# A change to a kernel

A Trainium2 kernel in Tile for eight cores. Each change is traced through the code before it is run; then its result is given, and at the end why.

## The inputs

From the reference program:

~~~python
kernel_name = 'mk_perceiver_d1_seqx_r2_d00bf1'
~~~

The reference program's inputs, by name, type and shape, before any split over the cores:

~~~text
x: bfloat16 [1, 512, 512]
ctx_1024: bfloat16 [1, 8192, 512]
L0_xattn_Wq: bfloat16 [512, 512]
L0_xattn_bq: bfloat16 [512]
L0_xattn_Wk: bfloat16 [512, 512]
L0_xattn_bk: bfloat16 [512]
L0_xattn_Wv: bfloat16 [512, 512]
L0_xattn_bv: bfloat16 [512]
L0_xattn_Wo: bfloat16 [512, 512]
L0_xattn_bo: bfloat16 [512]
L0_attn_W_Q: bfloat16 [512, 512]
L0_attn_W_K: bfloat16 [512, 512]
L0_attn_W_V: bfloat16 [512, 512]
L0_attn_W_O: bfloat16 [512, 512]
L0_attn_q_ln_w: bfloat16 [32]
L0_attn_q_ln_b: bfloat16 [32]
L0_attn_k_ln_w: bfloat16 [32]
L0_attn_k_ln_b: bfloat16 [32]
L0_attn_sparse_W_V: bfloat16 [16, 32, 128]
L0_attn_sparse_W_O: bfloat16 [16, 128, 32]
L0_ffn_Wg: bfloat16 [512, 8]
L0_ffn_W1: bfloat16 [8, 512, 1024]
L0_ffn_b1: bfloat16 [8, 1024]
L0_ffn_W2: bfloat16 [8, 1024, 512]
L0_ffn_b2: bfloat16 [8, 512]
~~~

## The kernel

This version passes the check below. Parts that the changes do not touch are left out, as marked.

~~~python
import concourse.bass as bass
import concourse.tile as tile
from concourse import mybir
from concourse.masks import make_identity
# ... lines 5 to 10 stand in the diff
PSUM = bass.MemoryType.PSUM
GROUPS = [list(range(8))]
ALL = ("core_a", "core_b", "hbm")
def input_shard_spec():
    return {
        "L0_ffn_W1": (ALL, None, None),
# ... lines 17 to 19 left out
def kernel(tc, ins, outs):
# ... lines 21 to 23 left out
    ctx = ins["ctx_1024"]
    pid = nc.sync.partition_id()
    V, S, T, G, SY = nc.vector, nc.scalar, nc.tensor, nc.gpsimd, nc.sync
    from contextlib import ExitStack
    with ExitStack() as st:
        cst = st.enter_context(tc.tile_pool(name="cst", bufs=1))
        wk = st.enter_context(tc.tile_pool(name="wk", bufs=2))
        w1p = st.enter_context(tc.tile_pool(name="w1p", bufs=1))
        pp = st.enter_context(tc.tile_pool(name="pp", bufs=4))
        ps_s = st.enter_context(tc.tile_pool(name="ps_s", bufs=3, space=PSUM))
        ps_o = st.enter_context(tc.tile_pool(name="ps_o", bufs=1, space=PSUM))
        ps_m = st.enter_context(tc.tile_pool(name="ps_m", bufs=1, space=PSUM))
        S.preload_act_table_set("natural_log_exp_and_others")
        def mm(o, l, r, start=True, stop=True, tp=None):
            T.matmul(o, lhsT=l, rhs=r, start=start, stop=stop, tile_position=tp)
        xs = cst.tile([128, 4, 512], BF, name="xs", tag="E")
        WkT = cst.tile([128, 4, 512], BF, name="WkT")
        WqT = cst.tile([128, 4, 512], BF, name="WqT")
# ... lines 42 to 48 stand in the diff
            SY.dma_start_transpose(out=ctxT[:, :, k * 256:(k + 1) * 256],
                                   in_=ctx[0, bass.ds(pid * 1024 + k * 256, 256), :])
        for i in range(4):
            SY.dma_start(out=xs[:, i, :], in_=x[0, i * 128:(i + 1) * 128, :])
        wload(WqT, "L0_xattn_Wq", 0, 1)
        wload(WkT, "L0_xattn_Wk", 0, 1)
        cload(0)
        wload(WvT, "L0_xattn_Wv", 0, 1)
        for k in range(1, 4):
            cload(k)
        for t, n in ((WqT, "q"), (WkT, "k"), (WvT, "v")):
# ... lines 60 to 65 stand in the diff
        make_identity(nc, idb[:])
        eps = cst.tile([128, 1], F32, name="eps")
        G.memset(eps[:], 1e-5)
        tiny = cst.tile([64, 1], F32, name="tiny")
        G.memset(tiny[:], 1e-18)
        rowok = cst.tile([64, 1], BF, name="rowok")
        G.memset(rowok[:], 0.0)
        for b in range(2):
            G.memset(rowok[32 * b:32 * b + 16, :], 1.0)
        def col4(name, dram, eng):
# ... lines 76 to 78 left out
            G.tensor_copy(f[:], t[:])
            return f
        bq = col4("bq", ins["L0_xattn_bq"], S)
        ones = cst.tile([128, 128], BF, name="ones")
        G.memset(ones[:], 1.0)
        bvf = col4("bv", ins["L0_xattn_bv"], G)
        blk = cst.tile([128, 128], BF, name="blk")
# ... lines 86 to 93 stand in the diff
            st6 = wk.tile([n, 6], F32, name=name + "6")
            V.bn_stats(st6[:], xin)
            mv = wk.tile([n, 2], F32, name=name + "mv")
            V.bn_aggr(mv[:], st6[:])
            rs = wk.tile([n, 1], F32, name=name + "rs")
            S.activation(rs[:], mv[:, 1:2], ACT.Ln, bias=eps[:n])
            S.activation(rs[:], rs[:], ACT.Exp, scale=-0.5)
            return mv, rs
        xnT = cst.tile([128, 4, 512], BF, name="xnT", tag="F")
# ... lines 103 to 110 stand in the diff
            p = ps_m.tile([128, 512], F32, name="pm")
# ... lines 112 to 132 stand in the diff
            for c in range(4):
                mm(p[:], WkT[:, c, g * 128:(g + 1) * 128], ctxT[:, c, ks], c == 0, c == 3)
            if eng == "S":
                S.copy(kT[:, g, ks], p[:])
            else:
                V.tensor_copy(kT[:, g, ks], p[:])
        def v_unit(g, lo, hi):
            p = ps_m.tile([128, hi - lo, 128], F32, name="pm")
            for kt in range(lo, hi):
                for c in range(4):
                    mm(p[:, kt - lo, :], ctxT[:, c, kt * 128:(kt + 1) * 128], WvT[:, c, g * 128:(g + 1) * 128], c == 0, c == 3)
            V.tensor_copy(vN[:, g, lo:hi, :], p[:])
        def combine(g):
# ... lines 146 to 161 stand in the diff
                SY.dma_start(out=aff[32 * j:32 * j + 32, i:i + 1], in_=ins[f"L0_attn_{n}"][:].rearrange("(p o) -> p o", o=1))
        afff = cst.tile([128, 4], F32, name="afff")
        G.tensor_scalar(afff[:, 0:2], aff[:, 0:2], SC, 0.0, OP.mult, OP.bypass)
        G.tensor_copy(afff[:, 2:4], aff[:, 2:4])
        swv = cst.tile([128, 16, 128], BF, name="swv")
        for h in range(4):
            SY.dma_start(out=swv[32 * h:32 * h + 32], in_=ins["L0_attn_sparse_W_V"].rearrange("h j k -> j h k"))
        swo = cst.tile([128, 16, 32], BF, name="swo")
        SY.dma_start(out=swo[:], in_=ins["L0_attn_sparse_W_O"].rearrange("h k d -> k h d"))
        wg = cst.tile([128, 4, 8], BF, name="wg")
        SY.dma_start(out=wg[:], in_=ins["L0_ffn_Wg"].rearrange("(c p) e -> p c e", p=128))
        w1 = cst.tile([128, 4, 1024], BF, name="w1")
        SY.dma_start(out=w1[:], in_=ins["L0_ffn_W1"][0].rearrange("(c p) h -> p c h", p=128))
        w2 = cst.tile([128, 8, 512], BF, name="w2")
        SY.dma_start(out=w2[:], in_=ins["L0_ffn_W2"][0].rearrange("(c p) h -> p c h", p=128))
        b1 = cst.tile([128, 8], BF, name="b1")
        SY.dma_start(out=b1[:], in_=ins["L0_ffn_b1"][0].rearrange("(c p) -> p c", p=128))
        b1f = cst.tile([128, 8], F32, name="b1f")
        G.tensor_copy(b1f[:], b1[:])
        b2 = cst.tile([8, 512], BF, name="b2")
        SY.dma_start(out=b2[:], in_=ins["L0_ffn_b2"][:, :])
# ... lines 183 to 214 stand in the diff
            V.tensor_scalar(owT[:, 0:16], p[:], 1.0 / 128, 0.0, OP.mult, OP.bypass)
        def m_unit(r0):
            p = ps_s.tile([64, 2, 512], F32, name="sp")
            for r in (r0, r0 + 1):
                for b in range(2):
                    c, j = divmod(2 * r + b, 4)
# ... lines 221 to 242 stand in the diff
            sps[t] = [ps_s.tile([128, 2, 512], F32, name="sp") for _ in range(2)]
            for j in range(4):
                r0 = 32 * j
                mm(sps[t][j // 2][:, j % 2, :], kT[r0:r0 + 32, g, kt * 128:(kt + 1) * 128], qT[r0:r0 + 32, g, :], tp=(r0, 0))
# ... lines 247 to 253 stand in the diff
                mm(st8["pd"][r0:r0 + 32, :], ones[:, 0:32], src[:, j, :], first, last, tp=(0, r0))
        def values(t):
            g, kt = divmod(t, 8)
            if kt == 0:
                st8["po"] = ps_o.tile([128, 512], F32, name="po")
# ... lines 259 to 273 stand in the diff
                    S.copy(snd[:, g, :, 64:128], sv)
                else:
# ... lines 276 to 284 stand in the diff
        for t in range(32):
# ... lines 286 to 297 stand in the diff
        mm(xb[:], ones[0:1, 0:64], bor[0:1, :], False, False)
        for c in range(4):
# ... lines 300 to 335 stand in the diff
            p2 = ps_s.tile([128, 2, 512], F32, name="sp")
            pq = p2[:, 0, 0:256]
            for g in range(4):
                for c in range(4):
                    mm(pq[:, g * 64:(g + 1) * 64], wT[:, i, c, g * 128:(g + 1) * 128], x1T[:, c, :], c == 0, c == 3)
            sq = wk.tile([128, 256], BF, name="sq")
            S.activation(sq[:], pq, ACT.Square)
            return pq, p2[:, 1, 0:256], sq
        def head_norm2(i, pq, pv, sq):
            mm(pv, blk[:], sq[:])
            S.activation(rstd[:, i], pv, ACT.Ln, bias=eps[:])
            S.activation(rstd[:, i], rstd[:, i], ACT.Exp, scale=-0.5)
            o = qk[:, i].rearrange("p g t -> p (g t)")
# ... lines 349 to 376 stand in the diff
                    for g in range(4):
                        for j2 in range(2):
                            j = 2 * hp + j2
                            js = slice(32 * j, 32 * j + 32)
                            o = t2 * 256 + g * 64
                            mm(sp[:, j2, o:o + 64], kE[js, g].rearrange("p r t -> p (r t)")[:, 2 * tp + t2::4], qk[js, 0, g, :], tp=(32 * j, 0))
                Pv = P2[tp][:].rearrange("p t (g j) q -> p j (t g) q", j=4)[:, 2 * hp:2 * hp + 2]
                S.activation(Pv, sp[:].rearrange("p j (x q) -> p j x q", q=64), ACT.Exp)
        def ztile(t):
            P = P2[t // 2][:, t % 2]
            for h in range(16):
# ... lines 388 to 409 stand in the diff
        V.bn_stats(st6[:], z[:])
# ... lines 411 to 417 stand in the diff
            S.activation(junk2[:], z[:], ACT.Sign, bias=nB[:, i:i + 1], accum_out=sB[:, i:i + 1])
            V.tensor_scalar(junk[:], z[:], tA[:, i:i + 1], 0.0, OP.is_ge, OP.add, accum_out=cA[:, i:i + 1])
            V.tensor_scalar(D[:, i:i + 1], sd[:], width, 0.0, OP.mult, OP.bypass)
            V.scalar_tensor_tensor(u[:], sB[:, i:i + 1], -0.5, cA[:, i:i + 1], OP.mult, OP.add)
            V.tensor_scalar(u[:], u[:], 256.0, floor, OP.subtract, OP.max)
            V.reciprocal(r[:], u[:])
# ... lines 424 to 482 stand in the diff
        m8 = wk.tile([64, 8], F32, name="m8")
        V.max(m8[:], lg[:])
        nm1 = wk.tile([64, 1], F32, name="nm1")
        V.tensor_scalar(nm1[:], m8[:, 0:1], -1.0, 0.0, OP.mult, OP.bypass)
        gt = wk.tile([64, 8], F32, name="gt")
        S.activation(gt[:], lg[:], ACT.Exp, bias=nm1[:])
        mk = wk.tile([64, 8], F32, name="mk")
        V.tensor_scalar(mk[:], lg[:], m8[:, 1:2], 0.0, OP.is_ge, OP.bypass)
# ... lines 491 to 502 left out
        def gate_T():
            pt = ps_m.tile([128, 5, 64], BF, name="pm")
            for i in range(4):
                T.transpose(pt[:, i, :], gsel[:, i].rearrange("t e a -> t (e a)"), idb[:64, :64])
            T.transpose(pt[0:8, 4, :], gw[:], idb[:64, :64])
            V.tensor_copy(gS[:], pt[:, 0:4, :])
# ... lines 509 to 517 stand in the diff
            p = p.rearrange("p (r i a) -> p r i a", r=8, i=4)
            if m % 2:
                V.tensor_scalar(ho, p, b1f[:, m:m + 1], 0.0, OP.add, OP.max)
            else:
                S.activation(ho, p, ACT.Relu, bias=b1f[:, m:m + 1])
            if m == 3:
                gate_T()
            if m == 6:
                xb = resume(*x2c)
                mm(xb[:], gT[:], b2[:], False, False)
# ... lines 528 to 536 stand in the diff
                S.copy(ys[:, i, 0:256], p[:, 0:256])
                V.tensor_copy(ys[:, i, 256:512], p[:, 256:512])
            elif i % 2:
                V.tensor_copy(ys[:, i, :], p)
            else:
                S.copy(ys[:, i, :], p)
            if i >= 2:
                lo = 0 if i == 2 else 3
                tile_mesh_alltoall_device(tc, yr[:, lo:i + 1].rearrange("p i d -> p (i d)"), ys[:, lo:i + 1].rearrange("p i d -> p (i d)"),
                                          "R (S a) f -> S (R a) f", replica_groups=GROUPS)
# ... lines 547 to 559 stand in the diff
~~~

## The check

Each version is built for the chip and then run in the instruction-level simulator with its race detector on. The run must end, and the outputs must be finite and agree with the reference within bounds. A version can fail by a data race, a semaphore race, a deadlock, NaN or inf, wrong values, a read of memory that it has not written, or a refusal by the build. The simulator fills memory that was never written with NaN and refuses most reads of bytes that still belong to an earlier tile. Tile gives a tile its slot at its first write; tiles of one tag take their slots in the order in which the code first writes them, while other ready work may be reordered; a deadlock over slots is found when the kernel is built.

## Change 1, to the kernel above

~~~diff
--- before.py
+++ after.py
@@ -5,6 +5,7 @@
 from concourse.kernels.custom_comms.mesh import tile_mesh_allgather_device, tile_mesh_alltoall_device
 BF = mybir.dt.bfloat16
 F32 = mybir.dt.float32
+I32 = mybir.dt.int32
 ACT = mybir.ActivationFunctionType
 OP = mybir.AluOpType
 AX = mybir.AxisListType
@@ -42,7 +43,7 @@
         WvT = cst.tile([128, 4, 512], BF, name="WvT")
         WoT = cst.tile([128, 4, 512], BF, name="WoT")
         WOT = cst.tile([128, 4, 512], BF, name="WOT")
-        ctxT = cst.tile([128, 4, 1024], BF, name="ctxT")
+        ctxT = cst.tile([128, 4, 1024], BF, name="ctxT", tag="A")
         def wload(t, n, lo, hi):
             SY.dma_start_transpose(out=t[:, :, lo * 128:hi * 128], in_=ins[n][lo * 128:hi * 128, :])
         def cload(k):
@@ -60,6 +61,9 @@
             wload(t, "L0_xattn_W" + n, 1, 4)
         wload(WoT, "L0_xattn_Wo", 0, 4)
         wload(WOT, "L0_attn_W_O", 0, 4)
+        wT = cst.tile([128, 2, 4, 512], BF, name="wT")
+        for i, n in enumerate(("L0_attn_W_Q", "L0_attn_W_K")):
+            SY.dma_start_transpose(out=wT[:, i], in_=ins[n][:, :])
         idw = cst.tile([128, 512], BF, name="idw")
         V.memset(idw[:], 0.0)
         idb = cst.tile([128, 128], BF, name="idb")
@@ -86,8 +90,6 @@
         G.memset(blk[:], 0.0)
         for b in range(4):
             G.memset(blk[32 * b:32 * b + 32, 32 * b:32 * b + 32], 1.0 / 32)
-        cen = cst.tile([128, 128], BF, name="cen")
-        G.tensor_sub(cen[:], idb[:], blk[:])
         zero = cst.tile([128, 32], BF, name="zero")
         G.memset(zero[:], 0.0)
         def ln_stats(xin, n, name):
@@ -103,8 +105,9 @@
         qT = cst.tile([128, 4, 512], BF, name="qT", tag="C")
         kT = cst.tile([128, 4, 1024], BF, name="kT", tag="D")
         vN = cst.tile([128, 4, 8, 128], BF, name="vN", tag="B")
-        snd = cst.tile([128, 4, 8, 128], BF, name="snd", tag="G")
+        snd = cst.tile([128, 4, 8, 128], BF, name="snd")
         rcv = cst.tile([128, 4, 8, 128], BF, name="rcv")
+        rdall = cst.tile([128, 4, 64], F32, name="rdall")
         aT = cst.tile([128, 4, 64], BF, name="aT")
         SC = 32 ** -0.5
         def warm(n, rhs=None):
@@ -112,21 +115,40 @@
             for _ in range(n):
                 mm(p[:], idw[:, 0:128], idw[:] if rhs is None else rhs)
         def x_tiles():
+            xn = [wk.tile([128, 512], BF, name=f"xn{i % 2}") for i in range(4)]
             warm(7)
-            for i in range(4):
-                mv, rs = ln_stats(xs[:, i, :], 128, "lx")
-                xn = wk.tile([128, 512], BF, name="xn")
-                V.tensor_scalar(xn[:], xs[:, i, :], mv[:, 0:1], rs[:], OP.subtract, OP.mult)
+            sts = {}
+            def apply(i):
+                mv, rs = sts[i]
+                V.tensor_scalar(xn[i][:], xs[:, i, :], mv[:, 0:1], rs[:], OP.subtract, OP.mult)
                 pt = ps_s.tile([128, 4, 128], BF, name="sp")
                 for c in range(4):
-                    T.transpose(pt[:, c, :], xn[:, c * 128:(c + 1) * 128], idb[:])
-                S.copy(xnT[:, :, i * 128:(i + 1) * 128], pt[:])
-                warm(1)
+                    T.transpose(pt[:, c, :], xn[i][:, c * 128:(c + 1) * 128], idb[:])
+                if i < 2:
+                    warm(1)
+                return pt
+            pts = {}
+            sts[0] = ln_stats(xs[:, 0, :], 128, "lx0")
+            sts[1] = ln_stats(xs[:, 1, :], 128, "lx1")
+            pts[0] = apply(0)
+            sts[2] = ln_stats(xs[:, 2, :], 128, "lx2")
+            pts[1] = apply(1)
+            S.copy(xnT[:, :, 0:128], pts[0][:])
+            sts[3] = ln_stats(xs[:, 3, :], 128, "lx3")
+            pts[2] = apply(2)
+            S.copy(xnT[:, :, 128:256], pts[1][:])
+            pts[3] = apply(3)
+            V.tensor_copy(xnT[:, :, 256:384], pts[2][:])
+            S.copy(xnT[:, :, 384:512], pts[3][:])
         def q_unit(g, pool=ps_m, nm="pm"):
             p = pool.tile([128, 512], F32, name=nm)
             for c in range(4):
                 mm(p[:], WqT[:, c, g * 128:(g + 1) * 128], xnT[:, c, :], c == 0, c == 3)
-            V.tensor_scalar(qT[:, g, :], p[:], bq[:, g:g + 1], SC, OP.add, OP.mult)
+            if g == 0:
+                S.activation(qT[:, g, 0:256], p[:, 0:256], ACT.Identity, bias=bq[:, g:g + 1])
+                V.tensor_scalar(qT[:, g, 256:512], p[:, 256:512], bq[:, g:g + 1], 0.0, OP.add, OP.bypass)
+            else:
+                V.tensor_scalar(qT[:, g, :], p[:], bq[:, g:g + 1], 0.0, OP.add, OP.bypass)
         def k_unit(g, hf, lo=0, hi=512, eng="V"):
             ks = slice(hf * 512 + lo, hf * 512 + hi)
             p = ps_m.tile([128, hi - lo], F32, name="pm")
@@ -146,16 +168,14 @@
             p = ps_m.tile([128, 128], F32, name="pm")
             for r in range(8):
                 mm(p[:], idb[:], rcv[:, g, r, :], r == 0, r == 7)
-            rd = wk.tile([128, 64], F32, name="rd")
-            V.reciprocal(rd[:], p[:, 64:128])
-            V.tensor_tensor(aT[:, g, :], p[:, 0:64], rd[:], OP.mult)
+            V.reciprocal(rdall[:, g, :], p[:, 64:128])
+            V.tensor_tensor(aT[:, g, :], p[:, 0:64], rdall[:, g, :], OP.mult)
         xo = cst.tile([64, 512], BF, name="xo")
         SY.dma_start(out=xo[:], in_=x[0, bass.ds(pid * 64, 64), :])
         bor = cst.tile([1, 512], BF, name="bor")
         SY.dma_start(out=bor[0:1, :], in_=ins["L0_xattn_bo"][:].rearrange("(o d) -> o d", o=1))
-        wqk = cst.tile([128, 3, 4, 512], BF, name="wqk")
-        for i, n in enumerate(("L0_attn_W_Q", "L0_attn_W_K", "L0_attn_W_V")):
-            SY.dma_start(out=wqk[:, i], in_=ins[n].rearrange("(g p) d -> p g d", p=128))
+        wv = cst.tile([128, 4, 512], BF, name="wv")
+        SY.dma_start(out=wv[:], in_=ins["L0_attn_W_V"].rearrange("(g p) d -> p g d", p=128))
         aff = cst.tile([128, 4], BF, name="aff")
         for j in range(4):
             for i, n in enumerate(("q_ln_w", "q_ln_b", "k_ln_w", "k_ln_b")):
@@ -183,32 +203,42 @@
         bvr = cst.tile([128, 4, 64], BF, name="bvr")
         for c in range(4):
             G.tensor_scalar(bvr[:, c, :], ones[:, 0:64], bvf[:, c:c + 1], 0.0, OP.mult, OP.bypass)
-        wT = cst.tile([128, 2, 4, 512], BF, name="wT")
         U = cst.tile([128, 4, 256], BF, name="U")
-        vw = cst.tile([128, 16], F32, name="vw")
         vwb = cst.tile([128, 4, 16], BF, name="vwb")
         owT = cst.tile([128, 32], BF, name="owT")
-        Mt = cst.tile([64, 8, 512], BF, name="Mt", tag="G")
+        Mt = cst.tile([64, 8, 512], BF, name="Mt", tag="B")
         G.memset(vwb[:], 0.0)
         G.memset(owT[:], 0.0)
-        for h in range(4):
-            V.tensor_reduce(vw[:, 4 * h:4 * h + 4], swv[:, 4 * h:4 * h + 4, :], AX.X, OP.add)
-        for h in range(4):
-            hs = slice(32 * h, 32 * h + 32)
-            G.tensor_scalar(vwb[hs, h, :], vw[hs, :], 1.0 / 128, 0.0, OP.mult, OP.bypass)
-        def w_unit(i, c):
-            p = ps_m.tile([128, 4, 128], F32, name="pm")
-            for g in range(4):
-                mm(p[:, g, :], wqk[:, i, g, c * 128:(c + 1) * 128], cen[:])
-            V.tensor_copy(wT[:, i, c, :], p[:].rearrange("p g o -> p (g o)"))
+        pool_work = []
+        def halve(src, dst, w):
+            pool_work.append(lambda: G.tensor_tensor(dst[:, :, 0:w], src[:, :, 0:w], src[:, :, w:2 * w], OP.add))
+            while w > 1:
+                w //= 2
+                pool_work.append(lambda w=w: G.tensor_tensor(dst[:, :, 0:w], dst[:, :, 0:w], dst[:, :, w:2 * w], OP.add))
+        vh = w1p.tile([128, 16, 64], F32, name="below")
+        halve(swv[:], vh, 64)
+        def fold_v():
+            for h in range(4):
+                hs = slice(32 * h, 32 * h + 32)
+                G.tensor_scalar(vwb[hs, h, :], vh[hs, :, 0], 1.0 / 128, 0.0, OP.mult, OP.bypass)
+        pool_work.append(fold_v)
+        for i in range(2):
+            wh = wT[:, i].rearrange("p c (h d) -> p (c h) d", d=32)
+            wm = w1p.tile([128, 64, 16], F32, name="wm")
+            halve(wh, wm, 16)
+            pool_work.append(lambda wm=wm: G.tensor_scalar(wm[:, :, 0:1], wm[:, :, 0:1], 1.0 / 32, 0.0, OP.mult, OP.bypass))
+            for q in range(4):
+                pool_work.append(lambda wm=wm, wh=wh, q=q: G.tensor_tensor(
+                    wh[:, 16 * q:16 * q + 16], wh[:, 16 * q:16 * q + 16],
+                    wm[:, 16 * q:16 * q + 16, 0:1].broadcast_to([128, 16, 32]), OP.subtract))
         def u_unit(c0):
-            p = ps_s.tile([128, 2, 512], F32, name="sp")
+            p = ps_m.tile([128, 2, 4, 64], F32, name="pm")
             for c in range(2):
                 for g in range(4):
-                    mm(p[:, c, g * 64:(g + 1) * 64], wqk[:, 2, g, (c0 + c) * 128:(c0 + c + 1) * 128], vwb[:].rearrange("p b h -> p (b h)"))
-            V.tensor_copy(U[:, c0:c0 + 2, :], p[:, :, 0:256])
+                    mm(p[:, c, g, :], wv[:, g, (c0 + c) * 128:(c0 + c + 1) * 128], vwb[:].rearrange("p b h -> p (b h)"))
+            V.tensor_copy(U[:, c0:c0 + 2, :], p[:].rearrange("p c g h -> p c (g h)"))
         def ow_unit():
-            p = ps_s.tile([128, 16], F32, name="sp")
+            p = ps_m.tile([128, 16], F32, name="pm")
             for j in range(4):
                 for h in range(16):
                     mm(p[32 * j:32 * j + 32, h:h + 1], swo[:, h, :], ones[:, 0:1], tp=(0, 32 * j))
@@ -221,22 +251,21 @@
                     js = slice(32 * j, 32 * j + 32)
                     mm(p[32 * b:32 * b + 32, r - r0, :], owT[js, :], WOT[js, c, :], tp=(32 * j, 32 * b))
             S.copy(Mt[:, r0:r0 + 2, :], p[:])
-        extra = [lambda i=i, c=c: w_unit(i, c) for i in range(2) for c in range(4)]
-        slots = {(0, 0): lambda: k_unit(0, 0, 256, 512), (0, 1): lambda: v_unit(0, 0, 4), (0, 2): lambda: k_unit(0, 1),
-                 (0, 3): lambda: q_unit(1), (0, 4): lambda: v_unit(0, 4, 8), (0, 5): lambda: k_unit(1, 0),
-                 (0, 6): lambda: v_unit(1, 0, 4), (0, 7): lambda: k_unit(1, 1), (1, 0): lambda: v_unit(1, 4, 8)}
+        slots = {(0, 0): lambda: (k_unit(0, 0, 256, 512), v_unit(0, 0, 2)), (0, 1): lambda: k_unit(0, 1),
+                 (0, 2): lambda: v_unit(0, 2, 4), (0, 3): lambda: q_unit(1), (0, 4): lambda: v_unit(0, 4, 8),
+                 (0, 5): lambda: k_unit(1, 0), (0, 6): lambda: v_unit(1, 0, 4), (0, 7): lambda: k_unit(1, 1),
+                 (1, 0): lambda: v_unit(1, 4, 8)}
         for g in range(1, 4):
             n = g + 1
             if g < 3:
                 for i, u in enumerate((lambda n=n: q_unit(n), lambda n=n: k_unit(n, 0), lambda n=n: k_unit(n, 1),
                                        lambda n=n: v_unit(n, 0, 4), lambda n=n: v_unit(n, 4, 8))):
                     slots[g, 2 + i] = u
+                slots[g, 7] = lambda g=g: combine(g - 1)
             else:
-                for i in range(2, 7):
-                    slots[g, i] = extra.pop(0)
-            if g > 1:
-                slots[g, 0] = extra.pop(0)
-            slots[g, 7] = lambda g=g: combine(g - 1)
+                for i, u in enumerate((lambda: u_unit(0), lambda: u_unit(2), lambda: combine(2))):
+                    slots[g, 2 + i] = u
+        slots[2, 0] = ow_unit
         sps, Ps, st8 = {}, {}, {}
         def scores(t):
             g, kt = divmod(t, 8)
@@ -247,7 +276,7 @@
         def exps(t):
             Ps[t] = pp.tile([128, 4, 512], BF, name="P")
             for hp in range(2):
-                S.activation(Ps[t][:, 2 * hp:2 * hp + 2, :], sps[t][hp][:], ACT.Exp)
+                S.activation(Ps[t][:, 2 * hp:2 * hp + 2, :], sps[t][hp][:], ACT.Exp, scale=SC)
         def dsum(src, first, last):
             for j in range(4):
                 r0 = 32 * j
@@ -259,15 +288,15 @@
             for j in range(4):
                 r0 = 32 * j
                 mm(st8["po"][r0:r0 + 32, :], vN[:, g, kt, r0:r0 + 32], Ps[t][:, j, :], kt == 0, kt == 7, tp=(0, r0))
-            if kt == 1:
-                st8["acc"] = w1p.tile([128, 4, 512], BF, name="acc")
-                V.tensor_tensor(st8["acc"][:], Ps[t - 1][:], Ps[t][:], OP.add)
-            elif 1 < kt < 6:
-                V.tensor_tensor(st8["acc"][:], st8["acc"][:], Ps[t][:], OP.add)
+            if g == 3 and kt == 6:
+                st8["pd"] = ps_m.tile([128, 512], F32, name="pm")
+                dsum(st8["acc"], True, False)
+                dsum(Ps[t], False, False)
             elif kt == 7:
-                st8["pd"] = ps_m.tile([128, 512], F32, name="pm")
-                dsum(Ps[t - 1], True, False)
-                dsum(st8["acc"], False, False)
+                if g < 3:
+                    st8["pd"] = ps_m.tile([128, 512], F32, name="pm")
+                    dsum(Ps[t - 1], True, False)
+                    dsum(st8["acc"], False, False)
                 dsum(Ps[t], False, True)
                 sv = st8["pd"][:].rearrange("p (s t) -> p s t", s=8)
                 if g == 3:
@@ -276,9 +305,17 @@
                     V.tensor_copy(snd[:, g, :, 64:128], sv)
                 V.tensor_copy(snd[:, g, :, 0:64], st8["po"][:].rearrange("p (s t) -> p s t", s=8))
                 tile_mesh_alltoall_device(tc, rcv[:, g], snd[:, g], replica_groups=GROUPS)
+        def accumulate(t):
+            kt = t % 8
+            if kt == 1:
+                st8["acc"] = w1p.tile([128, 4, 512], BF, name="acc")
+                V.tensor_tensor(st8["acc"][:], Ps[t - 1][:], Ps[t][:], OP.add)
+            elif 1 < kt < 6:
+                V.tensor_tensor(st8["acc"][:], st8["acc"][:], Ps[t][:], OP.add)
+        with tc.manual_schedule(engines={mybir.EngineType.PE, mybir.EngineType.Activation, mybir.EngineType.DVE}):
+            x_tiles()
         PEQ = tc.manual_schedule(engines={mybir.EngineType.PE})
         PEQ.__enter__()
-        x_tiles()
         q_unit(0, ps_s, "sp")
         k_unit(0, 0, 0, 256, "S")
         scores(0)
@@ -286,12 +323,22 @@
             exps(t)
             if t < 31:
                 scores(t + 1)
-            if t > 1:
+            if 1 < t < 31:
                 values(t - 2)
+            if t == 30:
+                values(29)
+            if t == 31:
+                values(30)
             u = slots.get(divmod(t, 8))
             if u:
                 u()
-        values(30)
+            if t > 0:
+                accumulate(t - 1)
+            if 10 <= t < 26:
+                for _ in range(2):
+                    if pool_work:
+                        pool_work.pop(0)()
+        assert not pool_work
         values(31)
         xb = ps_o.tile([64, 512], F32, name="po")
         mm(xb[:], idb[:64, :64], xo[:], True, False)
@@ -300,36 +347,29 @@
             mm(xb[:], bvr[:, c, :], WoT[:, c, :], False, False)
         for g in range(3):
             mm(xb[:], aT[:, g, :], WoT[:, g, :], False, False)
-        for e in extra:
-            e()
-        ow_unit()
-        u_unit(0)
-        u_unit(2)
         combine(3)
         mm(xb[:], aT[:, 3, :], WoT[:, 3, :], False, True)
-        warm(8)
-        def carry(name):
+        warm(4)
+        def carry(src, name):
             hi = cst.tile([64, 512], BF, name=name + "hi")
-            S.copy(hi[:], xb[:])
+            S.copy(hi[:], src[:])
             lo = cst.tile([64, 512], BF, name=name + "lo")
-            V.tensor_tensor(lo[:], xb[:], hi[:], OP.subtract)
+            V.tensor_tensor(lo[:], src[:], hi[:], OP.subtract)
             return hi, lo
         def resume(hi, lo):
             nb = ps_o.tile([64, 512], F32, name="po")
             mm(nb[:], idb[:64, :64], hi[:], True, False)
             mm(nb[:], idb[:64, :64], lo[:], False, False)
             return nb
-        def norm_T(name):
-            mv, rs = ln_stats(xb[:], 64, name)
-            xc = cst.tile([64, 512], BF, name=name + "b")
-            V.tensor_scalar(xc[:], xb[:], mv[:, 0:1], rs[:], OP.subtract, OP.mult)
+        def norm_T(src, name, mine):
+            mv, rs = ln_stats(src[:], 64, name)
+            xc = w1p.tile([64, 512], BF, name="xc")
+            V.tensor_scalar(xc[:], src[:], mv[:, 0:1], rs[:], OP.subtract, OP.mult)
             pt = ps_m.tile([128, 4, 64], BF, name="pm")
             for c in range(4):
                 T.transpose(pt[:, c, :], xc[:, c * 128:(c + 1) * 128], idb[:64, :64])
-            mine = cst.tile([128, 4, 64], BF, name=name + "m")
             V.tensor_copy(mine[:], pt[:])
-            return mine
-        x1T = norm_T("l1")
+        x1T = cst.tile([128, 4, 64], BF, name="x1T")
         qk = w1p.tile([128, 2, 4, 64], BF, name="qk")
         rstd = w1p.tile([128, 2, 256], F32, name="rstd")
         def head_norm(i):
@@ -349,28 +389,119 @@
             V.scalar_tensor_tensor(o, pq, afff[:, 2 * i:2 * i + 1], rstd[:, i], OP.mult, OP.mult)
             if i == 0:
                 V.tensor_scalar(o, o, afff[:, 1:2], 0.0, OP.add, OP.bypass)
+        norm_T(xb, "l1", x1T)
+        jr = w1p.tile([128, 256], BF, name="jr")
+        ok2 = w1p.tile([128, 2], F32, name="ok2")
+        rda = rdall[:].rearrange("p g t -> p (g t)")
         hk = head_norm(1)
-        hq = head_norm(0)
+        V.scalar_tensor_tensor(jr[:], rda, 1e-20, rda, OP.max, OP.is_equal, accum_out=ok2[:, 0:1])
+        V.scalar_tensor_tensor(jr[:], rda, 1e20, rda, OP.min, OP.is_equal, accum_out=ok2[:, 1:2])
+        okc = w1p.tile([128, 2], BF, name="okc")
+        V.tensor_scalar(okc[:], ok2[:], 255.5, 0.0, OP.is_ge, OP.bypass)
         head_norm2(1, *hk)
+        pf = ps_m.tile([1, 2], F32, name="pm")
+        mm(pf[:], ones[:, 0:1], okc[:])
+        fl2 = w1p.tile([1, 2], F32, name="fl2")
+        V.tensor_copy(fl2[:], pf[:])
+        flag1 = w1p.tile([1, 1], I32, name="flag1")
+        V.tensor_scalar(flag1[:], fl2[:, 0:1], fl2[:, 1:2], 255.5, OP.add, OP.is_le)
+        ENG1 = [mybir.EngineType.DVE, mybir.EngineType.Activation, mybir.EngineType.PE, mybir.EngineType.SP, mybir.EngineType.Pool]
+        bad1 = nc.values_load(flag1[0:1, 0:1], engines=ENG1, min_val=0, max_val=1)
+        with tc.If(bad1 > 0):
+            qo = w1p.tile([128, 4, 64], BF, name="qo")
+            SY.dma_start(out=qo[:], in_=qT[:, :, bass.ds(pid * 64, 64)])
+            mo, mn, den, cr, rs16 = (w1p.tile([64, 16], F32, name=f"f{i}") for i in range(5))
+            num = w1p.tile([64, 512], F32, name="z")
+            V.memset(mo[:], -3e38)
+            V.memset(den[:], 0.0)
+            V.memset(num[:], 0.0)
+            W = pp.tile([128, 4, 512], BF, name="P")
+            sS = pp.tile([64, 8, 128], F32, name="P")
+            Pb = pp.tile([64, 16, 128], BF, name="P")
+            PT = pp.tile([128, 2048], BF, name="P")[:, 0:1024].rearrange("p (h q) -> p h q", h=16)
+            cn, cT = W[:, 0], W[:, 1].rearrange("p (c k) -> p c k", c=4)
+            kc, vc = W[:, 2].rearrange("p (c k) -> p c k", c=4), W[:, 3]
+            with tc.For_i(0, 8192, 128) as k0:
+                SY.dma_start(out=cn, in_=ctx[0, bass.ds(k0, 128), :])
+                pt = ps_m.tile([128, 4, 128], BF, name="pm")
+                for c in range(4):
+                    T.transpose(pt[:, c, :], cn[:, c * 128:(c + 1) * 128], idb[:])
+                V.tensor_copy(cT, pt[:])
+                pk = ps_m.tile([128, 4, 128], F32, name="pm")
+                for g in range(4):
+                    for c in range(4):
+                        mm(pk[:, g, :], WkT[:, c, g * 128:(g + 1) * 128], cT[:, c, :], c == 0, c == 3)
+                V.tensor_copy(kc, pk[:])
+                pv = ps_m.tile([128, 512], F32, name="pm")
+                for c in range(4):
+                    mm(pv[:], cT[:, c, :], WvT[:, c, :], c == 0, c == 3)
+                V.tensor_copy(vc, pv[:])
+                ss = [ps_s.tile([64, 2, 4, 128], F32, name="sp") for _ in range(2)]
+                for j in range(4):
+                    js = slice(32 * j, 32 * j + 32)
+                    for g in range(4):
+                        mm(ss[j // 2][:, j % 2, g, :], qo[js, g, :], kc[js, g, :], tp=(32 * j, 0))
+                for i in range(2):
+                    V.tensor_reduce(mn[:, 8 * i:8 * i + 8], ss[i][:].rearrange("p j g k -> p (j g) k"), AX.X, OP.max)
+                V.tensor_tensor(mn[:], mn[:], mo[:], OP.max)
+                V.tensor_tensor(cr[:], mo[:], mn[:], OP.subtract)
+                S.activation(cr[:], cr[:], ACT.Exp, scale=SC)
+                V.tensor_copy(mo[:], mn[:])
+                for i in range(2):
+                    V.tensor_tensor(sS[:], ss[i][:].rearrange("p j g k -> p (j g) k"),
+                                    mn[:, 8 * i:8 * i + 8].unsqueeze(2).broadcast_to([64, 8, 128]), OP.subtract)
+                    S.activation(Pb[:, 8 * i:8 * i + 8], sS[:], ACT.Exp, scale=SC)
+                V.tensor_reduce(rs16[:], Pb[:], AX.X, OP.add)
+                V.tensor_tensor(den[:], den[:], cr[:], OP.mult)
+                V.tensor_tensor(den[:], den[:], rs16[:], OP.add)
+                pt = ps_m.tile([128, 16, 64], BF, name="pm")
+                for h in range(16):
+                    T.transpose(pt[:, h, :], Pb[:, h, :], idb[:64, :64])
+                V.tensor_copy(PT, pt[:])
+                po = ps_s.tile([64, 16, 32], F32, name="sp")
+                for j in range(4):
+                    for g in range(4):
+                        mm(po[:, 4 * j + g, :], PT[:, 4 * j + g, :], vc[:, (4 * g + j) * 32:(4 * g + j + 1) * 32])
+                nv = num[:].rearrange("p (h d) -> p h d", d=32)
+                V.tensor_tensor(nv, nv, cr[:].unsqueeze(2).broadcast_to([64, 16, 32]), OP.mult)
+                V.tensor_tensor(nv, nv, po[:], OP.add)
+            V.reciprocal(den[:], den[:])
+            ab = w1p.tile([64, 512], BF, name="xc")
+            V.tensor_tensor(ab[:].rearrange("p (g j d) -> p j g d", g=4, j=4), num[:].rearrange("p (j g d) -> p j g d", j=4, g=4),
+                            den[:].rearrange("p (j g) -> p j g", j=4).unsqueeze(3).broadcast_to([64, 4, 4, 32]), OP.mult)
+            pt = ps_m.tile([128, 4, 64], BF, name="pm")
+            for c in range(4):
+                T.transpose(pt[:, c, :], ab[:, c * 128:(c + 1) * 128], idb[:64, :64])
+            V.tensor_copy(aT[:], pt[:])
+            mm(xb[:], idb[:64, :64], xo[:], True, False)
+            mm(xb[:], ones[0:1, 0:64], bor[0:1, :], False, False)
+            for c in range(4):
+                mm(xb[:], bvr[:, c, :], WoT[:, c, :], False, False)
+            for g in range(4):
+                mm(xb[:], aT[:, g, :], WoT[:, g, :], False, g == 3)
+            norm_T(xb, "l1", x1T)
+            head_norm2(1, *head_norm(1))
         kE = cst.tile([128, 4, 8, 64], BF, name="kE", tag="E")
         tile_mesh_allgather_device(tc, kE[:], qk[:, 1], "R p g t -> S p g R t", replica_groups=GROUPS)
-        vm = cst.tile([64, 256], BF, name="vm")
         p = ps_m.tile([64, 256], F32, name="pm")
         for c in range(4):
             mm(p[:], x1T[:, c, :], U[:, c, :], c == 0, c == 3)
+        vm = cst.tile([64, 256], BF, name="vm")
         V.tensor_copy(vm[:], p[:])
-        head_norm2(0, *hq)
-        x1c = carry("x1")
         vE = cst.tile([128, 4, 272], BF, name="vE")
         G.memset(vE[:, :, 256:272], 0.0)
         tile_mesh_allgather_device(tc, vE[:, :, 0:256], vm[:], "R (a t) f -> S (R a) t f", {"t": 4, "a": 16}, replica_groups=GROUPS)
-        zd = ps_s.tile([64, 2, 512], F32, name="sp")
-        zn, dn = zd[:, 0], zd[:, 1]
+        head_norm2(0, *head_norm(0))
+        x1c = carry(xb, "x1")
+        warm(4)
+        zt_ = ps_s.tile([64, 512], F32, name="sp")
+        dt_ = ps_m.tile([64, 512], F32, name="pm")
+        zn, dn = zt_[:], dt_[:]
         for b in range(2):
             bs = slice(32 * b, 32 * b + 32)
             mm(zn[bs], zero[:, 0:32], idw[:], True, False, tp=(0, 32 * b))
         P2 = [pp.tile([128, 2, 16, 64], BF, name="P") for _ in range(2)]
-        for tp in range(2):
+        def ptile(tp):
             for hp in range(2):
                 sp = ps_s.tile([128, 2, 512], F32, name="sp")
                 for t2 in range(2):
@@ -388,22 +519,37 @@
                 for b in range(2):
                     bs = slice(32 * b, 32 * b + 32)
                     mm(zn[bs, 32 * h:32 * h + 32], vE[:, t, 16 * h:16 * h + 32], P[:, h, bs], False, t == 3 and h == 15, tp=(0, 32 * b))
+        def dtile(t):
             for b in range(2):
                 bs = slice(32 * b, 32 * b + 32)
-                mm(dn[bs], ones[:, 0:32], P[:, :, bs], t == 0, t == 3, tp=(0, 32 * b))
-        for t in range(4):
-            ztile(t)
+                mm(dn[bs], ones[:, 0:32], P2[t // 2][:, t % 2, :, bs], t == 0, t == 3, tp=(0, 32 * b))
+        ptile(0)
+        ptile(1)
+        for f in (lambda: dtile(0), lambda: dtile(1), lambda: ztile(0), lambda: ztile(1), lambda: dtile(2), lambda: dtile(3),
+                  lambda: ztile(2), lambda: ztile(3)):
+            f()
         rd = w1p.tile([64, 512], F32, name="rd2")
         S.activation(rd[:], dn, ACT.Ln)
         S.activation(rd[:], rd[:], ACT.Exp, scale=-1.0)
+        okd2 = w1p.tile([64, 2], F32, name="okd2")
+        jr2 = w1p.tile([64, 512], BF, name="junk2")
+        dsb = w1p.tile([64, 512], F32, name="below")
+        V.tensor_copy(dsb[:], dn)
+        V.scalar_tensor_tensor(jr2[:], dsb[:], 1e-15, dsb[:], OP.max, OP.is_equal, accum_out=okd2[:, 0:1])
+        V.scalar_tensor_tensor(jr2[:], dsb[:], 1e15, dsb[:], OP.min, OP.is_equal, accum_out=okd2[:, 1:2])
+        okd = w1p.tile([64, 1], F32, name="okd")
+        V.tensor_tensor(okd[:], okd2[:, 0:1], okd2[:, 1:2], OP.add)
+        ok = w1p.tile([64, 2], BF, name="ok")
+        V.tensor_scalar(ok[:, 0:1], okd[:], 1023.5, 0.0, OP.is_ge, OP.bypass)
         z = w1p.tile([64, 512], F32, name="z")
         V.tensor_tensor(z[:], zn, rd[:], OP.mult)
         _c = [0]
         def col(n=1):
             _c[0] += 1
             return w1p.tile([64, n], F32, name=f"c{_c[0]}")
-        iot, mv, sd, tA, nB, cA, sB, u, r, f, t2, tN, gap, D = (col(*a) for a in ((17,), (2,), (), (2,), (2,), (2,), (2,), (), (), (), (), (), (2,), (2,)))
-        G.iota(iot[:], [[1, 17]], 0, 0, allow_small_or_imprecise_dtypes=True)
+        NW = 24
+        iot, mv, sd, tA, nB, cA, sB, u, r, f, t2, tN, D = (col(*a) for a in ((NW + 1,), (2,), (), (2,), (2,), (2,), (2,), (), (), (), (), (), (2,)))
+        G.iota(iot[:], [[1, NW + 1]], 0, 0, allow_small_or_imprecise_dtypes=True)
         junk = w1p.tile([64, 512], F32, name="junk")
         junk2 = w1p.tile([64, 512], BF, name="junk2")
         st6 = col(6)
@@ -411,7 +557,7 @@
         V.bn_aggr(mv[:], st6[:])
         S.activation(sd[:], mv[:, 1:2], ACT.Ln, bias=tiny[:])
         S.activation(sd[:], sd[:], ACT.Exp, scale=0.5)
-        TGT = 119.0
+        TGT = 116.0
         def pair(i, lo, width, mean, floor, dst):
             V.scalar_tensor_tensor(tA[:, i:i + 1], sd[:], lo, mean, OP.mult, OP.add)
             V.scalar_tensor_tensor(nB[:, i:i + 1], sd[:], -width, tA[:, i:i + 1], OP.mult, OP.subtract)
@@ -424,59 +570,95 @@
             V.scalar_tensor_tensor(f[:], cA[:, i:i + 1], TGT, r[:], OP.subtract, OP.mult)
             V.scalar_tensor_tensor(dst, f[:], D[:, i:i + 1], tA[:, i:i + 1], OP.mult, OP.add)
         pair(0, 0.5, 0.38, mv[:, 0:1], 10.0, t2[:])
-        pair(1, -0.05, 0.1, t2[:], 3.0, tN[:])
+        pair(1, -0.05, 0.1, t2[:], 13.0, tN[:])
+        for r0 in range(0, 8, 2):
+            m_unit(r0)
         cnt = col()
         V.tensor_scalar(junk[:], z[:], tN[:], 0.0, OP.is_ge, OP.add, accum_out=cnt[:])
         below = w1p.tile([64, 512], F32, name="below")
         V.scalar_tensor_tensor(below[:], junk[:], -3e38, z[:], OP.mult, OP.add)
-        c17 = col(17)
-        V.tensor_copy(c17[:, 0:1], tN[:])
-        V.max(c17[:, 1:9], below[:])
-        V.match_replace(junk[:], c17[:, 1:9], below[:], -3e38)
-        V.max(c17[:, 9:17], junk[:])
-        pos, hot, thr, okr = col(), col(17), col(), col()
+        srt = col(NW + 1)
+        V.max(srt[:, 1:9], below[:])
+        pos, hot, thr, dev, miss = col(), col(NW + 1), col(), col(), col()
         V.tensor_scalar(pos[:], cnt[:], -1.0, 128.0, OP.mult, OP.add)
-        V.scalar_tensor_tensor(hot[:], iot[:], pos[:], c17[:], OP.is_equal, OP.mult, accum_out=thr[:])
-        dev = col()
-        V.tensor_scalar(dev[:], pos[:], -8.0, 0.0, OP.add, OP.bypass)
+        V.tensor_scalar(dev[:], pos[:], -0.5 * NW, 0.0, OP.add, OP.bypass)
         V.tensor_tensor(dev[:], dev[:], dev[:], OP.mult)
-        okb = w1p.tile([64, 1], BF, name="okb")
-        V.tensor_scalar(okb[:], dev[:], 64.5, 0.0, OP.is_le, OP.bypass)
-        pf = ps_m.tile([1, 1], F32, name="pm")
-        mm(pf[:], okb[:], rowok[:])
-        flag = w1p.tile([1, 1], mybir.dt.int32, name="flag")
-        V.tensor_scalar(flag[:], pf[:], 31.5, 0.0, OP.is_le, OP.bypass)
+        V.tensor_scalar(ok[:, 1:2], dev[:], 0.25 * NW * NW + 0.5, 0.0, OP.is_le, OP.bypass)
+        pf2 = ps_m.tile([1, 2], F32, name="pm")
+        mm(pf2[:, 0:1], ok[:, 0:1], ones[0:64, 0:1])
+        mm(pf2[:, 1:2], ok[:, 1:2], rowok[:])
+        V.match_replace(junk[:], srt[:, 1:9], below[:], -3e38)
+        V.max(srt[:, 9:17], junk[:])
+        fl = w1p.tile([1, 2], F32, name="fl")
+        V.tensor_copy(fl[:], pf2[:])
+        flag = w1p.tile([1, 2], I32, name="flag")
+        V.tensor_scalar(flag[:, 0:1], fl[:, 0:1], 63.5, 0.0, OP.is_le, OP.bypass)
+        V.tensor_scalar(flag[:, 1:2], fl[:, 0:1], fl[:, 1:2], 95.5, OP.add, OP.is_le)
+        V.tensor_copy(srt[:, 0:1], tN[:])
+        V.match_replace(below[:], srt[:, 9:17], junk[:], -3e38)
+        V.max(srt[:, 17:25], below[:])
+        V.scalar_tensor_tensor(hot[:], iot[:], pos[:], srt[:], OP.is_equal, OP.mult, accum_out=thr[:])
         zrow = cst.tile([64, 8, 64], BF, name="zrow")
         zv = z[:].rearrange("p (h s) -> p s h", h=16)
         zo = zrow[:].rearrange("p o t -> p (o t)").rearrange("p (s h) -> p s h", h=16)
         V.scalar_tensor_tensor(zo, zv, thr[:], zv, OP.is_ge, OP.mult)
-        redo = nc.values_load(flag[0:1, 0:1], engines=[mybir.EngineType.DVE], min_val=0, max_val=1)
-        with tc.If(redo > 0):
+        ENG2 = ENG1
+        badd = nc.values_load(flag[0:1, 0:1], engines=ENG2, min_val=0, max_val=1)
+        bad2 = nc.values_load(flag[0:1, 1:2], engines=ENG2, min_val=0, max_val=1)
+        with tc.If(bad2 > 0):
+            with tc.If(badd > 0):
+                zt = ps_s.tile([64, 512], F32, name="sp")
+                with tc.For_i(0, 4, 1) as g:
+                    qg = wk.tile([128, 64], BF, name="qg")
+                    V.tensor_copy(qg[:], qk[:, 0].rearrange("p g t -> p (g t)")[:, bass.ds(g * 64, 64)])
+                    kg = wk.tile([128, 512], BF, name="xn0")
+                    V.tensor_copy(kg[:], kE[:].rearrange("p g r t -> p (g r t)")[:, bass.ds(g * 512, 512)])
+                    vg = wk.tile([128, 4, 80], BF, name="vg")
+                    V.tensor_copy(vg[:], vE[:, :, bass.ds(g * 64, 80)])
+                    for j in range(4):
+                        js = slice(32 * j, 32 * j + 32)
+                        sp = ps_s.tile([64, 512], F32, name="sp")
+                        mm(sp[:], qg[js, :], kg[js, :], tp=(32 * j, 0))
+                        nm, dh = wk.tile([64, 1], F32, name="nm"), wk.tile([64, 1], F32, name="dh")
+                        V.tensor_reduce(nm[:], sp[:], AX.X, OP.max)
+                        V.tensor_scalar(nm[:], nm[:], -1.0, 0.0, OP.mult, OP.bypass)
+                        Pf = pp.tile([64, 512], F32, name="P")
+                        S.activation(Pf[:], sp[:], ACT.Exp, bias=nm[:], accum_out=dh[:])
+                        V.reciprocal(dh[:], dh[:])
+                        Pn = pp.tile([64, 512], BF, name="P")
+                        V.tensor_scalar(Pn[:], Pf[:], dh[:], 0.0, OP.mult, OP.bypass)
+                        pt = ps_m.tile([128, 4, 64], BF, name="pm")
+                        for t in range(4):
+                            T.transpose(pt[:, t, :], Pn[:, t::4], idb[:64, :64])
+                        PT = wk.tile([128, 4, 64], BF, name="PT")
+                        V.tensor_copy(PT[:], pt[:])
+                        for b in range(2):
+                            bs = slice(32 * b, 32 * b + 32)
+                            for t in range(4):
+                                mm(zt[bs, 32 * j:32 * j + 32], vg[:, t, 16 * j:16 * j + 32],
+                                   PT[:, t, bs], t == 0, t == 3, tp=(0, 32 * b))
+                    V.tensor_copy(z[:, bass.ds(g * 128, 128)], zt[:, 0:128])
             V.tensor_copy(junk[:], z[:])
             for rr in range(16):
-                V.max(c17[:, 0:8], junk[:])
+                V.max(srt[:, 0:8], junk[:])
                 if rr < 15:
-                    V.match_replace(junk[:], c17[:, 0:8], junk[:], -3e38)
-            V.scalar_tensor_tensor(zo, zv, c17[:, 7:8], zv, OP.is_ge, OP.mult)
+                    V.match_replace(junk[:], srt[:, 0:8], junk[:], -3e38)
+            V.scalar_tensor_tensor(zo, zv, srt[:, 7:8], zv, OP.is_ge, OP.mult)
         zall = cst.tile([64, 8, 64], BF, name="zall")
         tile_mesh_alltoall_device(tc, zall[:], zrow[:], replica_groups=GROUPS)
-        for r0 in range(0, 8, 2):
-            m_unit(r0)
-        hold = cst.tile([128, 512], BF, name="hold")
-        G.memset(hold[:], 0.0)
-        V.tensor_copy(hold[0:64, 0:1], cnt[:])
         xb = resume(*x1c)
-        warm(10, hold[:])
+        warm(6)
         for rr in range(8):
             mm(xb[:], zall[:, rr, :], Mt[:, rr, :], False, rr == 7)
-        warm(8)
-        x2m = norm_T("l2")
+        warm(5)
+        x2m = cst.tile([128, 4, 64], BF, name="x2m")
+        norm_T(xb, "l2", x2m)
         x2e = cst.tile([128, 4, 8, 64], BF, name="x2e", tag="F")
         tile_mesh_allgather_device(tc, x2e[:], x2m[:], "R p c t -> S p c R t", replica_groups=GROUPS)
         p = ps_m.tile([64, 8], F32, name="pm")
         for c in range(4):
             mm(p[:], x2m[:, c, :], wg[:, c, :], c == 0, c == 3)
-        x2c = carry("x2")
+        x2c = carry(xb, "x2")
         lg = wk.tile([64, 8], F32, name="lg")
         V.tensor_copy(lg[:], p[:])
         warm(6)
@@ -509,9 +691,7 @@
             V.tensor_copy(gT[:], pt[0:8, 4, :])
         hT = cst.tile([128, 8, 4, 8, 16], BF, name="hT", tag="B")
         for m in range(8):
-            if m % 2 == 0:
-                p2 = ps_s.tile([128, 2, 512], F32, name="sp")
-            p = p2[:, m % 2, :]
+            p = ps_s.tile([128, 512], F32, name="sp")[:]
             for c in range(4):
                 mm(p, w1[:, c, m * 128:(m + 1) * 128], x2e[:, c].rearrange("p r t -> p (r t)"), c == 0, c == 3)
             ho = hT[:, m].rearrange("p i r a -> p r i a")
@@ -528,9 +708,7 @@
         ys = cst.tile([128, 4, 512], BF, name="ys", tag="C")
         yr = cst.tile([128, 4, 512], BF, name="yr", tag="D")
         for i in range(4):
-            if i % 2 == 0:
-                p2 = ps_s.tile([128, 2, 512], F32, name="sp")
-            p = p2[:, i % 2, :]
+            p = ps_s.tile([128, 512], F32, name="sp")[:]
             for m in range(8):
                 mm(p, hT[:, m, i].rearrange("p r a -> p (r a)"), w2[:, m, :], m == 0, m == 7)
             if i == 3:
@@ -547,13 +725,9 @@
         for i in range(4):
             mm(xb[:], gS[:, i, :], yr[:, i, :], False, i == 3)
         PEQ.__exit__(None, None, None)
-        for hf in range(2):
-            hs = slice(256 * hf, 256 * hf + 256)
-            fo = cst.tile([64, 256], BF, name=f"fo{hf}")
-            if hf:
-                S.copy(fo[:], xb[:, hs])
-            else:
-                V.tensor_copy(fo[:], xb[:, hs])
-            fa = cst.tile([64, 8, 256], BF, name=f"fa{hf}")
-            tile_mesh_allgather_device(tc, fa[:], fo[:], "R p f -> S p R f", replica_groups=GROUPS)
-            SY.dma_start(out=out[0, :, hs].rearrange("(r t) d -> t r d", t=64), in_=fa[:])
+        fo = cst.tile([64, 512], BF, name="fo")
+        V.tensor_copy(fo[:, 0:256], xb[:, 0:256])
+        S.copy(fo[:, 256:512], xb[:, 256:512])
+        fa = cst.tile([64, 8, 512], BF, name="fa", tag="A")
+        tile_mesh_allgather_device(tc, fa[:], fo[:], "R p f -> S p R f", replica_groups=GROUPS)
+        SY.dma_start(out=out[0].rearrange("(r t) d -> t r d", t=64), in_=fa[:])
~~~

### Trace

1. Hunks in order.
 - I32 is added. ctxT gets tag A.
 - wT moves up and is filled by transposing DMAs from W_Q and W_K. cen goes.
 - snd loses tag G, and rdall [128,4,64] F32 is new.
 - x_tiles is rewritten with four xn tiles and four "sp" tiles.
 - q_unit drops SC, and exps gains `scale=SC`.
 - combine writes rdall. wqk shrinks to wv.
 - Mt takes tag B. w_unit is replaced by a list `pool_work` built by `halve`, with vh (w1p tag "below") and two wm tiles.
 - u_unit and ow_unit move to ps_m. Slots are redealt.
 - dsum and acc are split into values and accumulate.
 - The tail is reordered. If blocks bad1, bad2 and badd are added.
 - Selection widens to NW = 24.
 - The FFN takes one "sp" tile per step, and the output becomes one gather.

2. x_tiles: does the fourth "sp" tile find a slot? ps_s has 3 slots. Code order is `pts[0] = apply(0)`, `pts[1] = apply(1)`, `S.copy(xnT[:, :, 0:128], pts[0][:])`, `pts[2] = apply(2)`, `S.copy(xnT[:, :, 128:256], pts[1][:])`, `pts[3] = apply(3)`. Tile 3 needs the slot of tile 0, whose only reader stands earlier on Activation; that reader waits on the transposes of apply(0) and, in the fixed order, stands behind lx2's Ln and Exp, none of which needs tile 3. No cycle arises. The xn tiles are two of tag xn0 and two of xn1, with wk holding 2 of each, so all four fit.

3. The scale: `V.tensor_scalar(qT[:, g, :], p[:], bq[:, g:g + 1], 0.0, OP.add, OP.bypass)` leaves q + bq. `ACT.Exp, scale=SC` then multiplies the score by SC, which equals the old (q + bq)·SC product. The g = 0 half through `ACT.Identity, bias=bq` gives the same quantity.

4. values and accumulate: is acc complete when read?
 - For g = 0, accumulate(1) runs at t = 2 and creates acc. accumulate(5) runs at t = 6. values(7) runs at t = 9 and reads Ps[6], acc and Ps[7]. The next acc is created by accumulate(9) at t = 10, after that read.
 - For g = 3, accumulate(29) runs at the end of t = 30, and values(30) at t = 31 reads acc and Ps[30]. values(31) adds Ps[31].
 - pd holds the single ps_m slot from t = 31. No slots entry exists for (3, 7), so nothing asks for ps_m between.
 - exps(10) reuses the slot of Ps[6], last read at t = 9. The order holds.

5. pool_work: are there enough trips? vh's halve appends 1 + 6 = 7 and fold_v adds 1. Each wT half appends 1 + 4, a scale and 4 subtractions, which is 10. The total is 28. Trips t = 10 to 25 pop two each, 32 in all. `assert not pool_work` holds.

6. What does each entry of pool_work compute when it is popped? The code is:
`pool_work.append(lambda: G.tensor_tensor(dst[:, :, 0:w], src[:, :, 0:w], src[:, :, w:2 * w], OP.add))`
`while w > 1:` / `w //= 2` / `pool_work.append(lambda w=w: ...)`.
The loop lambdas bind w as a default. The first lambda does not. It reads halve's local w at call time, and the call comes from the main loop at t = 10 or later, long after halve has returned. By then the loop has driven w to 1.

7. Run by hand for `halve(swv[:], vh, 64)`.
 - While the list is built, w goes 64, 32, 16, 8, 4, 2, 1.
 - First pop at t = 10: w is 1, so the instruction is vh[:, :, 0:1] = swv[:, :, 0:1] + swv[:, :, 1:2]. It writes one column of 64 per h, and is legal in shape.
 - Second pop at t = 10: w = 32, so it reads vh[:, :, 0:32] and vh[:, :, 32:64]. Of these 64 columns only column 0 has a writer.

8. Could anything else have written those columns? vh is `w1p.tile([128, 16, 64], F32, name="below")`. The other tiles of that tag, dsb and below, are first written after the attention tail, later in code order. w1p has bufs=1 and the slot is vh's own from its first write. No memset of vh stands in the diff. Columns 1 to 63 are therefore untouched memory on every schedule, and the simulator's fill there is NaN.

9. The same for wm: `halve(wh, wm, 16)` runs its first lambda with w = 1 and writes wm[:, :, 0:1]. The next, w = 8, reads wm[:, :, 0:16], of which columns 1 to 15 have no writer. For the second wm the slot follows the first wm, whose columns were also only partly written. Its value would go through the `OP.subtract` entries into wT, and then into the head norms.

10. Does the broken sum matter if nothing stopped it? vh[:, :, 0] would become NaN at the later halvings. fold_v moves it to vwb, and u_unit at t = 26 and 27 moves it into U, vm and vE. So NaN would also reach z. It is a consequence of the read in step 7, which comes earlier.

11. Could something come before it at build time?
 - The "P" tiles in the bad1 block are W, sS, Pb and PT, four of 4096 bytes in pp's 4 slots.
 - u_unit's p is 2·4·64 fp32 = 2 KiB, one bank. The Trainium skill's PSUM page gives one matmul output at most one bank, and that is kept.
 - Mt under tag B replaces vN, last read by values(31); m_unit is called later.
 - fa takes ctxT's slot at 8192 bytes each.
 - GpSimd operands in pool_work are all SBUF, as the PSUM page requires.

12. Remaining thresholds, briefly. flag1 is 128 + 128 = 256 against 255.5, so 0 when good. flag[:, 0:1] compares 64 with 63.5. flag[:, 1:2] compares 64 + 32 = 96 with 95.5. pos − 12 squared is tested against 144.5, which covers 0 to 24. srt columns 0, 1:9, 9:17 and 17:25 all have writers before hot reads them. How the runtime If blocks reuse slots inside For_i lies with the builder, and nothing printed convicts them.

13. Weighing: the unbound w in halve's first lambda is certain on every schedule. It leaves vh columns 1 to 63 unwritten, and the very next Pool entry at t = 10 reads them. The forecast is a stop for a read of never-written memory. NaN further on is the second reading of the same fault.

Verdict before the run: it reads memory that it has not written, or goes out of bounds (chance of passing: 3 in 100).

### Result

The version read memory that it had not written, or went out of bounds.

~~~text
concourse.bass_interp.WorkerFailure: Worker process crashed during simulation: 1 (exit code 1), 2 (exit code 1), 3 (exit code 1), 4 (exit code 1), 5 (exit code 1), 6 (exit code 1), 7 (exit code 1), 8 (exit code 1)
Worker 1 raised RuntimeError: Attempt to read data for sbuf tensor wm_242 (id: 53) accessed memory that's partially uninitialized
(The other workers' errors are in this exception's `raised`, and on stderr.)
~~~

## Trying a fix

Steps 6 and 9 found this fault. The message's `wm_242` is a `wm` tile of step 9, not the `vh` of step 7: its `w = 8` entry reads columns 0:16, of which only column 0 was written. Binding `w` in the first lambda of `halve` cures both tiles.

~~~diff
--- before.py
+++ after.py
@@ -212,5 +212,5 @@
         pool_work = []
         def halve(src, dst, w):
-            pool_work.append(lambda: G.tensor_tensor(dst[:, :, 0:w], src[:, :, 0:w], src[:, :, w:2 * w], OP.add))
+            pool_work.append(lambda w=w: G.tensor_tensor(dst[:, :, 0:w], src[:, :, 0:w], src[:, :, w:2 * w], OP.add))
             while w > 1:
                 w //= 2
~~~

The first entry now writes 64 columns of `vh` and 16 of each `wm`, exactly what the next halving reads. The list keeps its 28 entries against 32 pops, and no tile grows. The remaining risk is a fault hidden behind the early stop: a race around the new If blocks, or wrong values in the selection with `NW = 24`. The hand recount of the thresholds and of `acc` favours a pass. Chance of passing: 77 in 100.

The patched version passed the check.

The run confirms that binding `w` in the first entry of `halve` is enough for the check; the patched version was not run on a chip. It cures the fault: the full first halving is computed for `vh` and each `wm`. It adds no order and gives up no part of the change. The other queued lambdas bind their loop values already, so no further place needs mending. The run does not show what the runtime If blocks compute when entered.

## Why change 1 failed

The rule, from the code, is Python's: a closure reads its variable when called, not when it is queued. The refusal of unwritten bytes is the checker's stated rule. Before the change, `V.tensor_reduce` wrote the sums into `vw` at once, and the queued `w_unit` lambdas bound `i=i, c=c`.

The fault would also give wrong values on a chip (not run): the first halving is lost, and whatever bytes the SBUF slot held enter the sums, and so the centred `wT` and `vwb`.

The trace in hindsight. The forecast was right, and by the real cause. Step 6 decided it, and the counts of steps 5, 7 and 9 hold on a recount.

Step 13 ranked the `vh` read first, in code order, while Worker 1 named the tile of step 9. Likely the scheduler ran the `wm` chain earlier, since only PE is under `PEQ` there and the `wT` loads stand well before that of `swv`; the message does not show it. The other workers' errors are not shown.

The first run settles that the build accepts the version, a doubt of step 11, and that the builder found no deadlock over slots in the runtime If blocks, which step 12 left to it. The patched version passed, so no second fault stood behind this one in the check. What those blocks compute when entered is not settled by either run.

To carry over. When instructions are queued as lambdas and issued later, check for each lambda which of its variables are reassigned after it is queued, which of them it binds by default argument, and what value each unbound one holds at the call. Then list which columns the first entry really writes before the next entry reads them.
